# A change to a kernel

A Trainium2 kernel in raw Bass. Each change is traced through the code before it is run; then its result is given, and at the end why.

## The inputs

From the reference program:

~~~python
kernel_name = 'mk_macaron_d1_jaxref_r8_2928b3'
~~~

The reference program's inputs, by name, type and shape:

~~~text
L0_attn_hidden_states: float32 [8, 256, 128]
L0_attn_Wq: float32 [128, 128]
L0_attn_Wk: float32 [128, 128]
L0_attn_Wv: float32 [128, 128]
L0_attn_conv_q: float32 [128, 4]
L0_attn_conv_k: float32 [128, 4]
L0_attn_conv_v: float32 [128, 4]
L0_attn_Wb: float32 [128, 4]
L0_attn_fir_s: float32 [128, 3]
L0_attn_fir_m: float32 [128, 15]
L0_attn_fir_l: float32 [128, 64]
L0_attn_gW1: float32 [2688, 256]
L0_attn_gb1: float32 [256]
L0_attn_gW2: float32 [256, 20]
L0_attn_gb2: float32 [20]
L0_attn_log_tau: float32 [4]
L0_attn_eps_logit: float32 [4, 5]
L0_attn_norm_w: float32 [32]
L0_attn_Wo: float32 [128, 128]
L0_ffn_w1_w: float32 [512, 128]
L0_ffn_w1_s: float32 [512]
L0_ffn_w2_w: float32 [512, 128]
L0_ffn_w2_s: float32 [512]
L0_ffn_h1_w: float32 [512, 512]
L0_ffn_h1_s: float32 [512]
L0_ffn_h2_w: float32 [512, 512]
L0_ffn_h2_s: float32 [512]
L0_ffn_w3_w: float32 [128, 512]
L0_ffn_w3_s: float32 [128]
~~~

## The kernel

This version passes the check below. Parts that the changes do not touch are left out, as marked.

~~~python
from contextlib import ExitStack
import concourse.bass as bass
from concourse import mybir
ALU = mybir.AluOpType
ACT = mybir.ActivationFunctionType
AX_X = mybir.AxisListType.X
F32 = mybir.dt.float32
F32R = mybir.dt.float32r
B, L, D, H, P = 8, 256, 128, 4, 5
DH = D // H
HID = 512
KT = HID // 128
TILE = 512
NT = B * L // TILE
NCH = L // DH
TAPS = 4
PAD = 4
HIST, WIN = 64, 96
LN_EPS, L2_EPS, RMS_EPS = 1e-5, 1e-6, 1e-5
HB, G = DH // 2, 2
NRING = 4
SPLIT = 11
def ffn_steps(f):
    last = f == 1
    s = [] if last else [("in", f, 0), ("in", f, 1), ("scan", f, 0)]
    s += [("mean", f, 0), ("mean", f, 1)]
    s += [("turn", 2, 1)] if last else [("flag", f, 0), ("scan", f, 1)]
    s += [("var", f, 0), ("var", f, 1)]
    for a in range(0, NT, 2):
# ... lines 30 to 33 left out
        elif more:
            s += [("gate", 2, 2), ("gate", 2, 3), ("up", f, a), ("logit", 2, 2), ("logit", 2, 3), ("up", f, b)]
        else:
            s += [("up", f, a)] + ([("out", f, 0), ("out", f, 1)] if last else []) + [("up", f, b)]
# ... lines 38 to 52 left out
FIR_ORDER = (0, 1, 4, 5, 8, 9, 12, 13, 10, 11, 14, 15, 2, 3, 6, 7)
def sums(q):
    return [(k, 2, q) for k in ("r1", "r2", "r3")]
def att_steps():
# ... lines 57 to 59 left out
              ("var", 2, t + 2), ("sumsq", 2, t)]
    s += [("qkv", 2, 2), ("gram", 2, 0), ("lmat", 2, 0), ("window", 2, 4), ("window", 2, 5), ("sumsq", 2, 2),
          ("qkv", 2, 3), ("solve", 2, 0), ("window", 2, 6), ("window", 2, 7), ("sumsq", 2, 3)]
    fir = [("fir", 2, i) for i in FIR_ORDER]
    s += fir[0:4] + [("gram", 2, 1), ("lmat", 2, 1), ("solve", 2, 2), ("xt", 2, 0)]
    s += [("token", 2, i) for i in (0, 1, 4, 5, 8, 9)] + fir[4:6]
    s += [("token", 2, i) for i in (2, 3, 6, 7, 10, 11)] + fir[6:8]
    s += [("window", 2, i) for i in range(8, 16)]
    for k in range(4):
        s += [("yy", 2, k), fir[8 + k]]
    s += [("turn4", 2, 0), ("sq", 2, 0), ("turn4", 2, 1), ("sq", 2, 1)] + sums(0) + [("sq", 2, 2)] + sums(1)
    s += [("sq", 2, 3), ("aq", 2, 0), fir[12], ("r1", 2, 2), ("aq", 2, 1), fir[13], ("r2", 2, 2), ("r3", 2, 2), ("sq", 2, 4),
          ("aq", 2, 2), fir[14], ("r1", 2, 3), ("aq", 2, 3), fir[15], ("r2", 2, 3), ("r3", 2, 3)]
    s += [("bo", 2, b) for b in range(4)] + [("sq", 2, 5)] + sums(4) + [("sq", 2, 6), ("xt", 2, 1)]
    ahead = [("yy", 2, k) for k in range(4, 8)] + [("aq", 2, k) for k in range(4, 8)]
    between = {1: [("r1", 2, 5)], 2: [("r2", 2, 5)], 3: [("r3", 2, 5)], 4: [("numbers", 2, 0)],
               5: [("r1", 2, 6)], 6: [("r2", 2, 6)], 7: [("r3", 2, 6)]}
    s += [("first", 2, 0)]
    for n in range(1, NCH):
        s += [("rec", 2, n), ahead[n - 1]] + between[n]
    s += [("turn3", 2, 0), ("sq", 2, 7), ("aq", 2, 7), ("bo", 2, 4), ("bo", 2, 5), ("bo", 2, 6)]
    s += sums(7) + [("turn", 2, 0), ("bo", 2, 7), ("sq", 2, 8), ("first", 2, 1), ("gate", 2, 0), ("gate", 2, 1)]
    half = [None] + [("rec", 2, NCH + n) for n in range(1, NCH)]
    s += sums(8) + [half[1], ("logit", 2, 0), half[2], ("logit", 2, 1),
                    ("lturn", 2, 0), half[3], ("soft", 2, 0), ("round", 2, 0), half[4], ("prob", 2, 0), ("mul", 2, 0),
                    half[5], ("addmix", 2, 0), ("mul", 2, 1), ("add", 2, 1), ("osq", 2, 1),
                    half[6], ("rms", 2, 0), half[7], ("scale", 2, 0), ("turn3", 2, 1), ("sq", 2, 9), ("wo", 2, 0), ("wo", 2, 1)]
    s += sums(9)
    return s
STEPS = ffn_steps(0) + att_steps() + ffn_steps(1)
RING_A = {"in": 1, "flag": 1, "gsum": 1, "up": KT, "hid1": KT, "hid2": KT, "out": 1, "qkv": 4, "window": 1, "token": 1, "fir": 1,
          "yy": 1, "bo": 1, "gate": 2, "logit": 1, "addmix": 1}
RING_D = {"mean": 1, "var": 1, "up": KT, "down": 1, "sumsq": 2, "gram": H, "aq": 1, "rec": 1,
          "wo": 1}
def ring_of(step):
    kind, _, i = step
    return RING_A.get(kind, 0), RING_D.get(kind, 0)
def before(kinds, weight=lambda s: 1):
    out, n = {}, 0
    for s in STEPS:
        out[s] = n
        if s[0] in kinds:
            n += weight(s)
    return out, n
ANY = {s[0] for s in STEPS}
A_AT, _ = before(ANY, lambda s: ring_of(s)[0])
D_AT, _ = before(ANY, lambda s: ring_of(s)[1])
LAYERS = ("up", "hid1", "hid2")
SET_AT, _ = before(LAYERS)
USED_AT, _ = before(("hid1", "hid2", "down"))
USERS = [s for s in STEPS if s[0] in ("hid1", "hid2", "down")]
NORM_AT, _ = before(("mean",))
VAR_AT, _ = before(("var",))
UP_AT, _ = before(("up",))
STATS = ((4, 0), (0, 0), (1, 0), (2, 0), (4, 1), (0, 1), (1, 1), (3, 0), (2, 1), (3, 1))
LAST_STAT = (7, 9)
FILL = {("up", 1, 1): [("lturn", 1)], ("up", 1, 2): [("soft", 1)], ("hid1", 0, 0): [("prob", 1)], ("hid1", 0, 1): [("mul", 2)],
        ("hid1", 0, 3): [("mul", 3)], ("hid1", 1, 0): [("add", 2)], ("hid1", 1, 1): [("osq", 2), ("add", 3)],
        ("hid1", 1, 3): [("osq", 3), ("rms", 1)], ("hid2", 0, 1): [("scale", 1)], ("hid2", 1, 1): [("wo", 2), ("wo", 3)]}
V = dict(s1=0, s2=4, g1=8, g2=12, s3=16, norm=17, ltau=18, gb2=19, gb1=20, epsl=22,
         atau=28, gbt=28, etau=29, eeps=30, lntau=35, s3h=36, itau=37, eps=38, rest=43, l2eps=44, lneps=45, rmseps=46,
         mtau=47, rt0=55, epsd=48)
NVEC = 27
ARENA = 38912
AO = dict(qs=0, ny=8960, kn=16384, vb=18432, kq=20480, ln=30208, vpad=34816,
          vk=0, bo=0, yu=4096, lmat0=32768, tinv0=33792, lmat1=6144, tinv1=7168, ssb=22016, alt=8192, vt0=24576, vt1=16384, aq1=19968, xt=14336, paths=24576,
          sq=36864, st=34816, stt=4096, hid=6144, lg=8192, pl=10240, small=12288,
          osq=23552, oc=36864)
def program(nc, d, out):
    ctx = ExitStack()
    with ctx:
        def sb(name, shape, dt=F32, c=ctx):
            return c.enter_context(nc.sbuf_tensor(name, shape, dt))
        def sem(name):
            return ctx.enter_context(nc.semaphore(name))
        ps_a = [ctx.enter_context(nc.psum_tensor(f"ps_a{i}", [128, 512], F32)) for i in range(NRING)]
        ps_d = ctx.enter_context(nc.psum_tensor("ps_d", [128, NRING, 512], F32))
        x_t = sb("x_t", [128, B * L])
        ident = sb("ident", [128, 128])
        mean_w = sb("mean_w", [128, 128])
        cent_w = sb("cent_w", [128, 128])
        head_w = sb("head_w", [128, 128])
        mask = sb("mask", [128, 2, DH])
        eye = sb("eye", [128, DH])
        gate_x = sb("gate_x", [128, 2, 2 * D], F32R)
        gate_s = sb("gate_s", [128, 2 * D])
        gate_2 = sb("gate_2", [128, 2, 128])
        wo_w = sb("wo_w", [128, D])
        low_max = sb("low_max", [128, 3])
# ... lines 149 to 155 left out
        c1 = ExitStack()
        w_f = [sb("w_f0", [128, 5632], F32R, c1)]
        conv_w = sb("conv_w", [128, 2, 13, 128], F32R, c1)
        acts = [sb("acts0", [128, 3, 2, KT, TILE], F32R, c1)]
        ghbuf = sb("ghbuf0", [128, 6, TILE], F32, c1)
        w_in = [sb("w_in0", [128, 5632], F32, c1), wst_1]
        sb("gap0", [128, AO["ln"] - 29952], F32, c1)
        ln_0 = sb("ln0", [128, 8, TILE], F32, c1)
        g_rows = sb("g_rows", [128, 2, P, 2 * D], F32, c1)
        sb("gap1", [128, ARENA - 36864], F32, c1)
        iobuf_0 = sb("iobuf0", [128, 4, 4, 128], F32, c1)
        xn_f = [sb("xn0", [128, 2, 2, TILE], F32R, c1)]
        c1.close()
        c2 = ExitStack()
        arena = sb("arena", [128, ARENA], F32, c2)
        xnp = sb("xnp", [128, 2, B, PAD + L], F32R, c2)
        c2.close()
        c3 = ExitStack()
        acts.append(sb("acts1", [128, 3, 2, KT, TILE], F32R, c3))
        sb("small1", [128, AO["xt"] - AO["small"]], F32, c3)
        w_f.append(sb("w_f1", [128, 5632], F32R, c3))
        gbuf_1 = sb("gbuf1", [128, 4, TILE], F32, c3)
        sb("gap2", [128, 512], F32, c3)
        hbuf_1 = sb("hbuf1", [128, 2, TILE], F32, c3)
        fin = sb("fin", [128, 2, TILE], F32, c3)
        sb("paths1", [128, AO["st"] - AO["paths"]], F32, c3)
        xn_1 = sb("xn1", [128, 2, 2, TILE], F32R, c3)
        iobuf_1 = sb("iobuf1", [128, 3, 4, 128], F32, c3)
        xn_f.append(xn_1)
        c3.close()
        def at(name, *shape):
            n = 1
            for s in shape:
                n *= s
            v = arena[:, AO[name]:AO[name] + n]
            if len(shape) == 1:
                return v
            names = "abcdef"[:len(shape)]
            return v.rearrange(f"p ({' '.join(names)}) -> p {' '.join(names)}", **dict(zip(names, shape)))
        def ln_bufs(f):
            if f == 1:
                v = at("paths", G, P, 2, TILE)
                return {k: v[:, 1, 1 + i] for i, k in enumerate(("xc", "sq", "y", "u"))}
            v = {0: ln_0, 2: at("ln", 8, TILE)}[f]
            return {k: v[:, 2 * i:2 * i + 2, :] for i, k in enumerate(("xc", "sq", "y", "u"))}
        gbuf = [ghbuf[:, 0:4], gbuf_1]
        hbuf = [ghbuf[:, 4:6], hbuf_1]
        store = [iobuf_1[:, i] for i in range(3)] + [wst_1[:, 5632:6144].rearrange("p (j c) -> p j c", j=4)]
        kq = at("kq", 2, 16, 128)
        kn = at("kn", 16, 128)
        vb = at("vb", 16, 128)
        vpad = at("vpad", B, HIST + L)
        vt = [at(f"vt{g}", 128, 32) for g in range(G)]
        alt = [at("alt", G, H, NCH, 3, DH)[:, 1 - g] for g in range(G)]
        xt = at("xt", G, H, NCH, DH)
        vk = at("vk", G, H, NCH, 2, DH)
        yu = at("yu", G, H, NCH, 2 * DH)
        bo = at("bo", G, NCH, 4, 2, DH)
        s_sb = at("ssb", G, 4, DH)
        aqs = (at("alt", G * H * NCH, 3, DH)[:, :, 0].rearrange("p (b n x) t -> p b n x t", b=4, n=NCH),
               at("aq1", 4, NCH, 2, DH))
        lmat, tinv = ([at(f"{name}{g}", DH, DH) for g in range(G)] for name in ("lmat", "tinv"))
        tmp_d, tmp_p = (at("xt", G, DH * DH)[:, g, 0:256] for g in range(G))
        pall = at("paths", G, P, DH, DH)[:, ::-1].rearrange("p g a t c -> p a g t c")
        paths = [pall[:, p] for p in range(P)]
        st = at("st", G, DH, 32)
        st_t = at("stt", B * L)
        hid = at("hid", 2, 2, TILE)
        pl = [at("pl", DH, 32), at("osq", DH, 32)]
        o_sq = at("osq", DH, DH)
        o_c = at("oc", 2 * TILE)
        sm = at("small", 1536)
        qs = at("qs", 10, TILE)
        sq_p = at("sq", 2, DH, DH)
        lg = [at("lg", 2 * TILE), at("paths", G, P, 2 * TILE)[:, 1, 0]]
        names = ("ld_x ld_x2 ld_up ld_hid ld_vec ld_proj ld_gate ld_late ld_w2 ld_t0 ld_t1 st_out "
                 "consts eps_set mask_done ld_h1 low_seen up_round h1_round hid_round w2_round conv_round vec_act "
                 "pe_a act_a pe_d dve_d dve_lo act_hi act_sq act_t dve_xn xn_pad pad_zero "
                 "act_ss act_nt dve_nrm eye_done l_turned pool_inv inv_done path4 state act_l nums summed act_osq "
                 "st_zero act_stat dve_stat act_norm path3 st_turned ld_h2 act_exp dve_sub mixed dve_ms act_rms "
                 "o_turned dve_step act_step pool_step").split()
        S = {n: sem(n) for n in names}
        x_dram = d["x"].rearrange("(a j p) c -> a p j c", j=4, p=128)
        out_dram = out.rearrange("(a j p) c -> a p j c", j=4, p=128)
        tflat = toep[:, :, :, :, :].rearrange("p a h d x -> p (a h d x)")
        taps = tflat[:, 0:1536]
        proj = tflat[:, 1536:2048].rearrange("p (i n) -> p i n", i=4)
        conv_s = tflat[:, 2048:2048 + 13 * 128].rearrange("p (i n) -> p i n", i=13)
        gx_s = tflat[:, 3712:3968]
# ... lines 245 to 249 left out
        ms, var, rt, t2 = (sm[:, 704 + 32 * k:736 + 32 * k] for k in range(4))
        ny = at("ny", 4, TILE)
        def low_halves(lo, hi):
            return w_in[0][:, lo:hi].bitcast(mybir.dt.int16).rearrange("p (n x) -> p n x", x=2)[:, :, 0]
        def vc(name, i=0, n=1):
            return vec[:, V[name] + i:V[name] + i + n]
        def tile(ap, t):
            return ap[:, t * TILE:(t + 1) * TILE]
        def tile2(ap, g):
            return ap[:, 2 * g * TILE:2 * (g + 1) * TILE]
        def chunked(ap, t):
            g, o = t // 2, 64 * (t % 2)
            return ap[:, NCH * g:NCH * g + NCH, o:o + 64].rearrange("p n (b t) -> p b n t", b=2)
        def plain(ap):
            return ap.rearrange("p (b n t) -> p b n t", b=2, n=NCH)
        def x_ready(e, f, t):
            if f == 0:
                e.wait_ge(S["act_a"], A_AT[("in", 0, t)] + 1)
            elif f == 2:
                e.wait_ge(S["dve_d"], D_AT[("down", 0, t)] + 1)
            else:
                e.wait_ge(S["dve_d"], D_AT[("wo", 2, t)] + 1)
        def part_entry(e, f):
            if f == 2:
                e.wait_ge(S["dve_d"], D_AT[("down", 0, NT - 1)] + 1)
                e.wait_ge(S["act_a"], A_AT[("gsum", 0, 1)] + 1)
                e.wait_ge(S["conv_round"], 1)
        def set_free(e, j):
            if j >= 3:
                user = USERS[j - 3]
                if user[0] == "down":
                    e.wait_ge(S["pe_d"], D_AT[user] + 1)
                else:
                    e.wait_ge(S["pe_a"], A_AT[user] + KT)
        ENTRY = {("qkv", 2, 0): 2}
        def load_weights(e, stage, first, second, rest):
            e.dma_start(stage[:, 0:512], d["w1"]).then_inc(first, 16)
            e.dma_start(stage[:, 512:1024], d["w2"]).then_inc(first, 16)
            for k, o in (("h1", 1024), ("h2", 3072)):
                e.dma_start(stage[:, o:o + 2048].rearrange("p (k n) -> p k n", k=KT),
                            d[k].rearrange("(k p) n -> p k n", p=128)).then_inc(second if k == "h1" else rest, 16)
            e.dma_start(stage[:, 5120:5632].rearrange("p (k n) -> p k n", k=KT),
                        d["w3"].rearrange("(k p) n -> p k n", p=128)).then_inc(rest, 16)
        def load_toep(e, grp):
            for h in range(H):
                rows = bass.AP(d["fir"].tensor, d["fir"].offset + (4 * h + grp) * 384 * 8, [[24, WIN], [8, WIN], [1, 8]])
                e.dma_start(toep[0:WIN, grp % 2, h], rows).then_inc(S[f"ld_t{grp % 2}"], 16)
        blk = ctx.enter_context(nc.Block())
        @blk.sync
        def _(e):
# ... lines 300 to 306 left out
            e.dma_start(gx_s, d["gW1"][0:D, :]).then_inc(S["ld_proj"], 16)
            e.dma_start(gate_2[:, :, :], d["gW2"].rearrange("(k p) n -> p k n", p=128)).then_inc(S["ld_late"], 16)
            e.dma_start(wo_w[:, :], d["Wo"]).then_inc(S["ld_late"], 16)
            for pair in range(2):
# ... lines 311 to 331 left out
        def _(e):
            step = [0]
            def own(ins):
                step[0] += 1
                ins.then_inc(S["pool_step"], 1)
                e.wait_ge(S["pool_step"], step[0])
# ... lines 338 to 361 left out
            own(e.memset(xnp[:, 0, :, 0:PAD].bitcast(F32), 0.0))
            e.memset(xnp[:, 1, :, 0:PAD].bitcast(F32), 0.0).then_inc(S["xn_pad"], 1)
            part_entry(e, 2)
            own(e.memset(vpad[:, :, 0:HIST], 0.0))
# ... lines 366 to 383 left out
            e.wait_ge(S["pe_a"], A_AT[("window", 2, 15)] + 1)
            e.memset(st[:, :, :, 4 * P:32], 0.0).then_inc(S["st_zero"], 1)
        @blk.scalar
        def _(e):
            step = [0]
            def own(ins):
                step[0] += 1
                ins.then_inc(S["act_step"], 1)
            def settle():
                e.wait_ge(S["act_step"], step[0])
# ... lines 394 to 396 left out
            def numbers():
                e.wait_ge(S["ld_vec"], 16)
                own(e.activation(vc("atau"), vc("ltau"), ACT.Abs))
                settle()
                own(e.activation(vc("etau"), vc("atau"), ACT.Exp, scale=-1.0))
                own(e.activation(vc("eeps", 0, P), vc("epsl", 0, P), ACT.Exp, scale=-1.0))
                settle()
                e.activation(vc("lntau"), vc("etau"), ACT.Ln, bias=1.0).then_inc(S["vec_act"], 1)
            def squares(q):
                p, g = STATS[q]
                if q >= 2:
                    e.wait_ge(S["dve_stat"], q - 1)
                if p == 4:
                    e.wait_ge(S["path4"], G)
                if p == 3:
                    e.wait_ge(S["path3"], g + 1)
                e.activation(sq_p[:, q % 2], paths[p][:, g], ACT.Square).then_inc(S["act_stat"], 1)
            def preload(table):
                settle()
                own(e.activation(vc("rt0"), vc("lneps"), table))
# ... lines 417 to 429 left out
            for s in STEPS:
# ... lines 431 to 436 left out
                if kind == "in":
                    e.wait_ge(S["pe_a"], a + 1)
                    e.activation(tile(x_t, i), bank[:, :], ACT.Copy).then_inc(S["act_a"], 1)
                    if s == ("in", 0, 1):
                        e.wait_ge(S["ld_up"], 32)
                        e.activation(w_f[0][:, 0:1024], w_in[0][:, 0:1024], ACT.Copy).then_inc(S["up_round"], 1)
                elif kind == "gsum":
                    r = slice(64 * i, 64 * i + 64)
                    e.wait_ge(S["pe_a"], a + 1)
                    e.activation(gate_s[r, :], bank[r, 0:2 * D], ACT.Copy).then_inc(S["act_a"], 1)
                elif kind == "mean":
# ... lines 448 to 450 left out
                    e.wait_ge(S["pe_d"], dd + 1)
                    e.activation(lnb[f]["sq"][:, i % 2], ps_d[:, dd % NRING], ACT.Square).then_inc(S["act_sq"], 1)
                elif kind == "var":
                    e.wait_ge(S["pe_d"], dd + 1)
                    own(e.activation(lnb[f]["y"][:, i % 2], ps_d[:, dd % NRING], ACT.Abs_reciprocal_sqrt,
                                     bias=vc("lneps")))
                    settle()
                    e.activation(lnb[f]["sq"][:, i % 2], lnb[f]["y"][:, i % 2], ACT.Square, scale=0.5 ** 0.5).then_inc(S["act_t"], 1)
                    if s == ("var", 0, 1):
                        own(e.activation(vc("rt0"), vc("lneps"), ACT.Silu))
                        e.wait_ge(S["ld_h1"], 16)
                        e.activation(w_f[0][:, 1024:3072], w_in[0][:, 1024:3072], ACT.Copy).then_inc(S["h1_round"], 1)
                elif kind == "up":
                    j = SET_AT[s]
# ... lines 465 to 467 left out
                    for m in range(KT + 1):
                        if m < KT:
                            gi = KT * j + m
                            e.wait_ge(S["pe_a"], a + m + 1)
                            if gi >= 4:
                                e.wait_ge(S["dve_lo"], gi - 3)
                            e.activation(gbuf[f][:, gi % 4], ps_a[(a + m) % NRING][:, :], ACT.Silu,
                                         scale=vc("s1", m)).then_inc(S["act_a"], 1)
                        if m:
# ... lines 477 to 484 left out
                elif kind == "gram":
                    e.wait_ge(S["dve_nrm"], NT * (i + 1) // 2)
                    for h in range(H):
                        e.wait_ge(S["pe_d"], dd + h + 1)
                        e.activation(alt[i][:, h, :, 0], ps_d[:, (dd + h) % NRING].rearrange(
                            "p (n a t) -> p n a t", n=NCH, a=2)[:, :, 0], ACT.Copy).then_inc(S["act_l"], 1)
                elif kind in ("hid1", "hid2"):
                    j = SET_AT[s]
                    set_free(e, j)
                    for m in range(KT):
# ... lines 495 to 497 left out
                        e.wait_ge(S["dve_lo"], gi - 3)
                        src = ps_a[(a + m) % NRING]
                        e.activation(gbuf[f][:, gi % 4], src[:, :], ACT.Gelu, scale=sc).then_inc(S["act_step"], 1)
                        step[0] += 1
                        e.activation(acts[f][:, j % 3, 0, m], src[:, :], ACT.Gelu, scale=sc).then_inc(S["act_a"], 1)
                        for k, n in FILL.get((kind, i, m), ()) if f else ():
                            late(k, n)
                elif kind == "qkv":
# ... lines 506 to 510 left out
                    for w in range(4):
                        e.wait_ge(S["pe_a"], a + w + 1)
                        src = ps_a[(a + w) % NRING][:, :]
                        if w == 2:
                            e.activation(vpad[:, 2 * i:2 * i + 2, HIST:HIST + L],
# ... lines 516 to 523 left out
                elif kind == "sumsq":
                    for w in range(2):
                        y = ny[:, 2 * w + i % 2]
                        e.wait_ge(S["pe_d"], dd + w + 1)
                        own(e.activation(y, ps_d[:, (dd + w) % NRING], ACT.Abs_reciprocal_sqrt, bias=vc("l2eps")))
                        settle()
                        e.activation(qs[:, 6 + 2 * w + i % 2], y, ACT.Square, scale=0.5 ** 0.5).then_inc(S["act_nt"], 1)
# ... lines 531 to 548 left out
                elif kind == "yy":
                    e.wait_ge(S["pe_a"], a + 1)
                    e.activation(yu[:, i // 4, i % 4].rearrange("p n c -> p (n c)"), bank[:, :], ACT.Copy
                                 ).then_inc(S["act_a"], 1)
                elif kind == "bo":
                    e.wait_ge(S["pe_a"], a + 1)
                    e.activation(bo[:, i // 4, :, i % 4].rearrange("p n x c -> p n (x c)"),
                                 bank[:, :].rearrange("p (n c) -> p n c", n=NCH), ACT.Copy).then_inc(S["act_a"], 1)
                elif kind == "sq":
                    squares(i)
                    if i == LAST_STAT[0]:
                        preload(ACT.Sqrt)
                elif kind == "turn":
                    e.wait_ge(S["dve_stat"], LAST_STAT[i] + 1)
                    e.activation(st[:, i, :, 3:4 * P:4], st[:, i, :, 1:4 * P:4], ACT.Sqrt).then_inc(S["act_norm"], 1)
                    preload(ACT.Abs_reciprocal_sqrt if i else ACT.Gelu)
                elif kind == "round":
                    e.wait_ge(S["ld_w2"], 32)
                    e.wait_ge(S["ld_h2"], 48)
                    e.activation(w_f[1][:, :], w_in[1][:, 0:5632], ACT.Copy).then_inc(S["w2_round"], 1)
                elif kind == "gate":
                    if i >= 2:
                        e.wait_ge(S["pe_a"], A_AT[("logit", 2, i - 2)] + 1)
                    for m in range(2):
                        e.wait_ge(S["pe_a"], a + m + 1)
                        e.activation(hid[:, i % 2, m], ps_a[(a + m) % NRING][:, :], ACT.Gelu,
                                     bias=vc("gb1", m)).then_inc(S["act_a"], 1)
                    if i == 3:
                        preload(ACT.Silu)
                elif kind == "logit":
                    if i == 0:
                        e.wait_ge(S["nums"], 1)
                    if i == 2:
                        e.wait_ge(S["o_turned"], 1)
                    e.wait_ge(S["pe_a"], a + 1)
                    e.activation(tile(lg[i // 2], i % 2), bank[:, :], ACT.Identity, bias=vc("gbt"), scale=vc("itau")
                                 ).then_inc(S["act_a"], 1)
                    if i == 1:
                        preload(ACT.Exp)
                elif kind == "addmix":
                    e.wait_ge(S["pe_a"], a + 1)
                    src = bank[:, :].rearrange("p (t c) -> p t c", c=DH)
                    own(e.activation(paths[0][:, i, 0:HB], src, ACT.Copy))
                    e.activation(o_sq[:, 0:HB], src, ACT.Square).then_inc(S["act_a"], 1)
                elif kind in ("soft", "osq", "rms"):
                    late(kind, i)
                elif kind == "out":
# ... lines 596 to 599 left out
        def _(e):
            def take_a(n):
                if n >= NRING:
                    e.wait_ge(S["act_a"], n - NRING + 1)
                return ps_a[n % NRING]
            def take_d(n):
                if n >= NRING:
                    e.wait_ge(S["dve_d"], n - NRING + 1)
                return ps_d[:, n % NRING]
            any_low = {}
            def if_low(which, layer, s):
                if which not in any_low:
                    n = ("up", "hid1", "hid2").index(which)
                    e.wait_ge(S["act_a"], A_AT[("flag", 0, n)] + 1)
                    any_low[which] = e.value_load(low_any[0:1, n:n + 1], min_val=0, max_val=2 ** 23)
                with e.If(any_low[which] > 0):
                    layer(s, True)
                with e.If(any_low[which] < 1):
                    layer(s, False)
            def products(bank, f, r, acts_hi, acts_lo, low, start, stop):
                hi, lo = (acts_hi.bitcast(F32), acts_lo.bitcast(F32)) if low else (acts_hi, acts_lo)
                w = w_in[f][:, r] if low else w_f[f][:, r]
                e.matmul(bank, w, hi, start=start, stop=False)
                return e.matmul(bank, w, lo, start=False, stop=stop)
            def up(s, low):
                kind, f, i = s
                x = xn_f[f][:, i % 2]
                for m in range(KT):
                    for bank, o, done in ((take_a(A_AT[s] + m)[:, :], 0, "pe_a"), (take_d(D_AT[s] + m), 512, "pe_d")):
                        r = slice(o + 128 * m, o + 128 * m + 128)
                        products(bank, f, r, x[:, 0], x[:, 1], low, True, True).then_inc(S[done], 1)
            def down(s, low):
                kind, f, i = s
                c, bank = USED_AT[s], take_d(D_AT[s])
                x = acts[f][:, c % 3]
                for k in range(KT):
                    e.wait_ge(S["dve_lo"], KT * c + k + 1)
                    r = slice(5120 + 128 * k, 5120 + 128 * k + 128)
                    last = products(bank, f, r, x[:, 0, k], x[:, 1, k], low, k == 0, k == KT - 1)
                last.then_inc(S["pe_d"], 1)
            def hidden(s, low):
                kind, f, i = s
                a, c = A_AT[s], USED_AT[s]
                o = 1024 if kind == "hid1" else 3072
                for m in range(KT):
                    bank = take_a(a + m)
                    for k in range(KT):
                        if m == 0:
                            e.wait_ge(S["dve_lo"], KT * c + k + 1)
                        r = slice(o + 512 * k + 128 * m, o + 512 * k + 128 * m + 128)
                        last = products(bank[:, :], f, r, acts[f][:, c % 3, 0, k], acts[f][:, c % 3, 1, k], low,
                                        k == 0, k == KT - 1)
                    last.then_inc(S["pe_a"], 1)
                    if s == ("hid2", 1, 1) and m == 1:
                        wo(2)
                        wo(3)
            def wo(i):
                e.wait_ge(S["o_turned"], i // 2 + 1)
                e.matmul(take_d(D_AT[("wo", 2, i)]), wo_w[:, :], tile(o_c, i % 2), start=True, stop=True).then_inc(S["pe_d"], 1)
            e.wait_ge(S["consts"], 1)
            for s in STEPS:
                kind, f, i = s
                a, dd = A_AT[s], D_AT[s]
                if kind == "in":
                    e.wait_ge(S["ld_x" if i < 2 else "ld_x2"], 32)
                    bank = take_a(a)
                    for j in range(4):
                        last = e.transpose(bank[:, 128 * j:128 * j + 128], iobuf_0[:, i, j, :], ident[:, :])
                    last.then_inc(S["pe_a"], 1)
                elif kind == "gsum":
                    bank = take_a(a)
                    e.wait_ge(S["ld_gate"], 32 * (i + 1))
                    e.wait_ge(S["mask_done"], 1)
                    for p in range(P):
                        for h2 in range(2):
                            r = slice(64 * i + 32 * h2, 64 * i + 32 * h2 + 32)
                            last = e.matmul(bank[r, 0:2 * D], pick[:, 16 - 4 * p:48 - 4 * p], g_rows[:, h2, p],
                                            start=p == 0, stop=p == P - 1)
                    last.then_inc(S["pe_a"], 1)
                elif kind == "mean":
                    x_ready(e, f, i)
                    e.matmul(take_d(dd), cent_w[:, :], tile(x_t, i), start=True, stop=True
                             ).then_inc(S["pe_d"], 1)
                elif kind == "var":
                    e.wait_ge(S["act_sq"], NORM_AT[("mean", f, i)] + 1)
                    e.matmul(take_d(dd), mean_w[:, :], lnb[f]["sq"][:, i % 2], start=True, stop=True
                             ).then_inc(S["pe_d"], 1)
                elif kind == "up":
                    if i == 0:
                        e.wait_ge(S["w2_round" if f else "up_round"], 1)
                    e.wait_ge(S["dve_xn"], VAR_AT[("var", f, i)] + 1)
                    if_low("up", up, s)
                elif kind in ("hid1", "hid2"):
                    if s == ("hid1", 0, 0):
                        e.wait_ge(S["h1_round"], 1)
                    if s == ("hid2", 0, 0):
                        e.wait_ge(S["hid_round"], 1)
                    if_low(kind, hidden, s)
                elif kind == "flag":
                    e.wait_ge(S["low_seen"], i + 1)
                    e.matmul(take_a(a)[:, 0:1], mean_w[:, :], low_max[:, i:i + 1], start=True, stop=True
                             ).then_inc(S["pe_a"], 1)
                elif kind == "down":
                    if_low("hid2", down, s)
                elif kind == "qkv":
                    if i == 0:
                        e.wait_ge(S["xn_pad"], 1)
                    e.wait_ge(S["dve_xn"], VAR_AT[("var", 2, i)] + 1)
                    for w in range(4):
                        bank = take_a(a + w)[:, :].rearrange("p (b t) -> p b t", b=2)
                        todo = [(w * TAPS + j, 1 + j) for j in range(TAPS)] if w < 3 else [(12, PAD)]
                        todo = [(ww, o, hw, hx) for ww, o in todo for hw, hx in ((0, 0), (0, 1), (1, 0))]
                        for n, (ww, o, hw, hx) in enumerate(todo):
                            last = e.matmul(bank, conv_w[:, hw, ww], xnp[:, hx, 2 * i:2 * i + 2, o:o + L],
                                            start=n == 0, stop=n == len(todo) - 1)
                        last.then_inc(S["pe_a"], 1)
                elif kind == "sumsq":
                    for w in range(2):
                        e.wait_ge(S["act_ss"], 2 * i + w + 1)
                        e.matmul(take_d(dd + w), head_w[:, :], qs[:, 6 + 2 * w + i % 2], start=True, stop=True
                                 ).then_inc(S["pe_d"], 1)
                elif kind in ("window", "token"):
# ... lines 722 to 725 left out
                    if kind == "window" and i % 4 == 0:
                        e.wait_ge(S["act_a"], A_AT[("qkv", 2, i // 4)] + 3)
                    bank = take_a(a)
                    for w in range(4):
                        if kind == "window":
# ... lines 731 to 736 left out
                elif kind == "gram":
                    e.wait_ge(S["dve_nrm"], NT * (i + 1) // 2)
                    for h in range(H):
                        bank = take_d(dd + h)
                        r = slice(32 * h, 32 * h + 32)
                        for n in range(NCH):
                            for b in range(4):
                                c = slice(32 * b, 32 * b + 32)
                                last = e.matmul(bank[c, 64 * n:64 * n + 64].rearrange("p (a t) -> p a t", a=2),
                                                kn[r, NCH * i + n, c], kq[r, :, NCH * i + n, c],
                                                start=True, stop=True)
                        last.then_inc(S["pe_d"], 1)
                elif kind == "fir":
# ... lines 750 to 752 left out
                    if i % 2 == 0:
                        e.wait_ge(S[f"ld_t{grp % 2}"], 64 * (3 - grp // 2 if half else 1 + grp // 2))
                    bank = take_a(a)
                    for c4 in range(4):
                        dl = 4 * (i % 2) + c4
                        for h in range(H):
                            last = e.matmul(bank[32 * h:32 * h + 32, WIN * c4:WIN * c4 + WIN],
                                            vt[half][0:WIN, DH * h + 8 * grp + dl, :], toep[0:WIN, grp % 2, h, :, dl],
                                            start=True, stop=True)
                    last.then_inc(S["pe_a"], 1)
                elif kind == "yy":
                    g, h = i // 4, i % 4
                    e.wait_ge(S["inv_done"], g + 1)
                    e.wait_ge(S["act_a"], A_AT[("token", 2, 11)] + 1)
                    bank = take_a(a)
                    for n in range(NCH):
                        for b in range(4):
                            r = slice(32 * b, 32 * b + 32)
                            last = e.matmul(bank[r, 64 * n:64 * n + 64], xt[r, g, h, n],
                                            vk[r, g, h, n].rearrange("p x c -> p (x c)"), start=True, stop=True)
                    last.then_inc(S["pe_a"], 1)
                elif kind in ("aq", "bo"):
                    g, b = i // 4, i % 4
                    e.wait_ge(S["act_a"], A_AT[("yy", 2, 4 * g + 3)] + 1)
                    bank, r = take_d(dd) if kind == "aq" else take_a(a), slice(32 * b, 32 * b + 32)
                    for n in range(1 if kind == "aq" else 0, NCH):
                        for h in range(H):
                            c, o = slice(32 * h, 32 * h + 32), DH if kind == "aq" else 0
                            last = e.matmul(bank[c, 64 * n:64 * n + 64], yu[r, g, h, n, o:o + DH],
                                            alt[g][r, h, n, 1:3].rearrange("p x c -> p (x c)"), start=True, stop=True)
                    last.then_inc(S["pe_d" if kind == "aq" else "pe_a"], 1)
                elif kind == "rec":
                    g, n = i // NCH, i % NCH
                    if n == 1:
                        e.wait_ge(S["dve_d"], D_AT[("aq", 2, 4 * g + 3)] + 1)
                    e.wait_ge(S["state"], (NCH - 1) * g + n)
                    bank = take_d(dd)
                    for b in range(4):
                        for h in range(H):
                            r = slice(32 * h, 32 * h + 32)
                            last = e.matmul(bank[r, 64 * b:64 * b + 64].rearrange("p (x t) -> p x t", x=2), s_sb[r, g, b],
                                            aqs[g][r, b, n], start=True, stop=True)
                    last.then_inc(S["pe_d"], 1)
                elif kind == "gate":
                    e.wait_ge(S["st_turned"], i // 2 + 1)
                    for m in range(2):
                        c = slice(128 * m, 128 * m + 128)
                        bank = take_a(a + m)[:, :]
                        for n, (hw, hx) in enumerate(((0, 0), (0, 1), (1, 0))):
                            e.matmul(bank.rearrange("p (b t) -> p b t", b=2), gate_x[:, hw, c],
                                     xnp[:, hx, 2 * i:2 * i + 2, PAD:PAD + L], start=n == 0, stop=False)
                        e.matmul(bank, gate_s[:, c], tile(st_t, i), start=False, stop=True).then_inc(S["pe_a"], 1)
                elif kind == "logit":
                    bank = take_a(a)[:, :]
                    if i == 0:
                        e.wait_ge(S["ld_late"], 32)
                    for m in range(2):
                        e.wait_ge(S["act_a"], A_AT[("gate", 2, i)] + m + 1)
                        last = e.matmul(bank, gate_2[:, m, :], hid[:, i % 2, m], start=m == 0, stop=m == 1)
                    last.then_inc(S["pe_a"], 1)
                elif kind == "addmix":
                    e.wait_ge(S["mixed"], 1)
                    bank = take_a(a)[:, :].rearrange("p (t c) -> p t c", c=DH)
                    for p in range(P):
                        last = e.matmul(bank, ident[:, :], paths[p][:, i, 0:HB], start=p == 0, stop=p == P - 1)
                    last.then_inc(S["pe_a"], 1)
                elif kind == "wo" and i < 2:
                    wo(i)
                elif kind == "out":
                    e.wait_ge(S["dve_d"], D_AT[("down", 1, i)] + 1)
                    bank = take_a(a)
                    for j in range(4):
                        last = e.transpose(bank[:, 128 * j:128 * j + 128], fin[:, i % 2, 128 * j:128 * j + 128], ident[:, :])
                    last.then_inc(S["pe_a"], 1)
        @blk.vector
        def _(e):
            step = [0]
            def own(ins):
                step[0] += 1
                ins.then_inc(S["dve_step"], 1)
            def settle():
                e.wait_ge(S["dve_step"], step[0])
            def numbers():
                e.wait_ge(S["vec_act"], 1)
                own(e.tensor_scalar(vc("mtau"), vc("ltau"), 0.0, 0.5, ALU.max, ALU.add))
                own(e.tensor_scalar(vc("epsd", 0, P), vc("eeps", 0, P), 1.0, 5.0, ALU.add, ALU.mult))
                settle()
                own(e.tensor_tensor(vc("mtau"), vc("mtau"), vc("lntau"), ALU.add))
                own(e.reciprocal(vc("eps", 0, P), vc("epsd", 0, P)))
# ... lines 842 to 847 left out
            def projections():
# ... lines 849 to 853 left out
                own(e.tensor_copy(conv_s[:, 12], proj[:, 3]))
                own(e.tensor_copy(gate_x[:, 0], gx_s))
                settle()
                own(e.tensor_copy(conv_w[:, 0], conv_s))
                own(e.tensor_tensor(gate_x[:, 1], gx_s, gate_x[:, 0].bitcast(F32), ALU.subtract))
                settle()
                e.tensor_tensor(conv_w[:, 1], conv_s, conv_w[:, 0].bitcast(F32), ALU.subtract
# ... lines 861 to 863 left out
            def refine(bank, half_y2, y, centred, src, eps, out, shape, done, freed):
                own(e.scalar_tensor_tensor(out=half_y2, in0=bank, scalar=eps, in1=half_y2, op0=ALU.add, op1=ALU.mult))
                e.scalar_tensor_tensor(out=src, in0=centred, scalar=-1.0, in1=y, op0=ALU.mult, op1=ALU.mult
                                       ).then_inc(S["dve_d"], done)
                e.wait_ge(S["dve_d"], freed)
                settle()
                for o, h, v in zip(out, shape(half_y2), shape(src)):
                    own(e.scalar_tensor_tensor(out=o, in0=h, scalar=1.5, in1=v, op0=ALU.subtract, op1=ALU.mult))
            def late(kind, i):
                if kind == "wo":
                    dd = D_AT[("wo", 2, i)]
                    e.wait_ge(S["pe_d"], dd + 1)
                    e.tensor_tensor(tile(x_t, i), tile(x_t, i), ps_d[:, dd % NRING], ALU.add).then_inc(S["dve_d"], 1)
                elif kind == "lturn":
                    e.wait_ge(S["act_a"], A_AT[("logit", 2, 2 * i + 1)] + 1)
                    own(e.transpose(pl[i].rearrange("p t c -> p (t c)"),
                                    lg[i].rearrange("p (x t) -> p t x", t=DH)))
                    settle()
                elif kind == "soft":
                    lo5 = pl[i][:, :, 0:P]
                    own(e.tensor_reduce(mx, lo5, AX_X, ALU.max))
                    settle()
# ... lines 886 to 922 left out
                elif kind == "scale":
# ... lines 924 to 935 left out
                    e.transpose(o_c.rearrange("p (x t) -> p t x", t=DH), paths[0][:, i].rearrange("p t c -> p (t c)")
                                ).then_inc(S["o_turned"], 1)
            def substitute(first, last):
                for j in range(first, last):
                    k = DH - 1 - j
# ... lines 941 to 950 left out
            for s in STEPS:
# ... lines 952 to 999 left out
                elif kind == "scan":
                    lo, hi = ((0, 1024), (1024, 3072), (3072, 5632))[i]
                    e.wait_ge(S[("ld_up", "ld_h1", "ld_hid")[i]], (32, 16, 32)[i])
                    e.tensor_reduce(low_max[:, i:i + 1], low_halves(lo, hi), AX_X, ALU.max,
                                    apply_absolute_value=True).then_inc(S["low_seen"], 1)
                    if i == 2:
                        e.tensor_copy(w_f[0][:, 3072:5632], w_in[0][:, 3072:5632]).then_inc(S["hid_round"], 1)
                elif kind in ("hid1", "hid2"):
                    j = SET_AT[s]
# ... lines 1009 to 1083 left out
                elif kind == "first":
                    e.wait_ge(S["act_a"], A_AT[("bo", 2, 4 * i + 3)] + 1)
                    e.transpose(s_sb[:, i].rearrange("p b c -> p (b c)"), bo[:, i, 0, :, 1]).then_inc(S["state"], 1)
                elif kind == "rec":
                    g, n = i // NCH, i % NCH
# ... lines 1089 to 1092 left out
                    if n < NCH - 1:
                        e.wait_ge(S["dve_d"], dd + 1)
                        e.transpose(s_sb[:, g].rearrange("p b c -> p (b c)"), bo[:, g, n, :, 1]).then_inc(S["state"], 1)
                elif kind == "turn3":
                    e.wait_ge(S["dve_d"], dd)
                    e.transpose(paths[3][:, i].rearrange("p t c -> p (t c)"),
                                bo[:, i, :, :, 0].rearrange("p n b t -> p t b n")).then_inc(S["path3"], 1)
                elif kind in ("r1", "r2", "r3"):
                    p, g = STATS[i]
# ... lines 1102 to 1116 left out
                elif kind == "turn":
# ... lines 1118 to 1120 left out
                    e.transpose(tile2(st_t, i).rearrange("p (x t) -> p t x", t=DH),
                                st[:, i].rearrange("p t c -> p (t c)")).then_inc(S["st_turned"], 1)
                elif kind == "numbers":
                    numbers()
# ... lines 1125 to 1128 left out
_OUT = (B * L, D)
def lay_out(x):
    import numpy as np
    def cols(name):
        return np.asarray(x[name]).reshape(-1, 128).T
# ... lines 1134 to 1142 left out
    vec = [cols("L0_ffn_w1_s"), cols("L0_ffn_w2_s"), cols("L0_ffn_h1_s"), cols("L0_ffn_h2_s"), cols("L0_ffn_w3_s"),
           np.tile(a["L0_attn_norm_w"], H)[:, None], np.repeat(a["L0_attn_log_tau"], DH)[:, None],
# ... lines 1145 to 1155 left out
def kernel(**inputs):
    import concourse.bacc as bacc
    from concourse.bass_utils import run_bass_kernel_spmd
    nc = bacc.Bacc("TRN2", target_bir_lowering=False, num_devices=1)
    arrays = lay_out(inputs)
    d = {k: nc.dram_tensor("in_" + k, v.shape, mybir.dt.from_np(v.dtype), kind="ExternalInput").ap() for k, v in arrays.items()}
    out = nc.dram_tensor("y", _OUT, F32, kind="ExternalOutput").ap()
    program(nc, d, out)
    r = run_bass_kernel_spmd(nc, [{"in_" + k: v for k, v in arrays.items()}], core_ids=[0])
    return r.results[0]["y"].reshape(B, L, D)
~~~

## The check

Each version is built for the chip and then run in the instruction-level simulator with its race detector on. The run must end, and the outputs must be finite and agree with the reference within bounds. A version can fail by a data race, a semaphore race, a deadlock, NaN or inf, wrong values, a read of memory that it has not written, or a refusal by the build. The simulator fills memory that was never written with NaN and refuses most reads of bytes that still belong to an earlier tile.

## Change 1, to the kernel above

~~~diff
--- before.py
+++ after.py
@@ -78,7 +78,7 @@
     for n in range(1, NCH):
         s += [("rec", 2, n), ahead[n - 1]] + between[n]
     s += [("turn3", 2, 0), ("sq", 2, 7), ("aq", 2, 7), ("bo", 2, 4), ("bo", 2, 5), ("bo", 2, 6)]
-    s += sums(7) + [("turn", 2, 0), ("bo", 2, 7), ("sq", 2, 8), ("first", 2, 1), ("gate", 2, 0), ("gate", 2, 1)]
+    s += sums(7) + [("turn", 2, 0), ("sq", 2, 8), ("gate", 2, 0), ("gate", 2, 1), ("bo", 2, 7), ("first", 2, 1)]
     half = [None] + [("rec", 2, NCH + n) for n in range(1, NCH)]
     s += sums(8) + [half[1], ("logit", 2, 0), half[2], ("logit", 2, 1),
                     ("lturn", 2, 0), half[3], ("soft", 2, 0), ("round", 2, 0), half[4], ("prob", 2, 0), ("mul", 2, 0),
@@ -123,7 +123,7 @@
 ARENA = 38912
 AO = dict(qs=0, ny=8960, kn=16384, vb=18432, kq=20480, ln=30208, vpad=34816,
           vk=0, bo=0, yu=4096, lmat0=32768, tinv0=33792, lmat1=6144, tinv1=7168, ssb=22016, alt=8192, vt0=24576, vt1=16384, aq1=19968, xt=14336, paths=24576,
-          sq=36864, st=34816, stt=4096, hid=6144, lg=8192, pl=10240, small=12288,
+          sq=36864, st=34816, stt=4096, hid=6144, hid0=16384, lg=8192, pl=10240, small=12288,
           osq=23552, oc=36864)
 def program(nc, d, out):
     ctx = ExitStack()
@@ -220,7 +220,7 @@
         paths = [pall[:, p] for p in range(P)]
         st = at("st", G, DH, 32)
         st_t = at("stt", B * L)
-        hid = at("hid", 2, 2, TILE)
+        hid = [at("hid0", 2, 2, TILE), at("hid", 2, 2, TILE)]
         pl = [at("pl", DH, 32), at("osq", DH, 32)]
         o_sq = at("osq", DH, DH)
         o_c = at("oc", 2 * TILE)
@@ -571,7 +571,7 @@
                         e.wait_ge(S["pe_a"], A_AT[("logit", 2, i - 2)] + 1)
                     for m in range(2):
                         e.wait_ge(S["pe_a"], a + m + 1)
-                        e.activation(hid[:, i % 2, m], ps_a[(a + m) % NRING][:, :], ACT.Gelu,
+                        e.activation(hid[i // 2][:, i % 2, m], ps_a[(a + m) % NRING][:, :], ACT.Gelu,
                                      bias=vc("gb1", m)).then_inc(S["act_a"], 1)
                     if i == 3:
                         preload(ACT.Silu)
@@ -653,6 +653,10 @@
                     if s == ("hid2", 1, 1) and m == 1:
                         wo(2)
                         wo(3)
+            def keep_warm(bank, n):
+                for _ in range(n):
+                    e.matmul(bank.rearrange("p (b t) -> p b t", b=2), gate_x[:, 0, 0:128], xnp[:, 0, 0:2, PAD:PAD + L],
+                             start=True, stop=True)
             def wo(i):
                 e.wait_ge(S["o_turned"], i // 2 + 1)
                 e.matmul(take_d(D_AT[("wo", 2, i)]), wo_w[:, :], tile(o_c, i % 2), start=True, stop=True).then_inc(S["pe_d"], 1)
@@ -687,6 +691,9 @@
                 elif kind == "up":
                     if i == 0:
                         e.wait_ge(S["w2_round" if f else "up_round"], 1)
+                        if f == 0:
+                            for _ in range(20):
+                                e.matmul(take_a(a)[:, :], w_f[0][:, 0:128], w_f[0][:, 0:512], start=True, stop=True)
                     e.wait_ge(S["dve_xn"], VAR_AT[("var", f, i)] + 1)
                     if_low("up", up, s)
                 elif kind in ("hid1", "hid2"):
@@ -794,6 +801,8 @@
                                             aqs[g][r, b, n], start=True, stop=True)
                     last.then_inc(S["pe_d"], 1)
                 elif kind == "gate":
+                    if i % 2 == 0:
+                        keep_warm(take_a(a)[:, :], 8)
                     e.wait_ge(S["st_turned"], i // 2 + 1)
                     for m in range(2):
                         c = slice(128 * m, 128 * m + 128)
@@ -808,15 +817,18 @@
                         e.wait_ge(S["ld_late"], 32)
                     for m in range(2):
                         e.wait_ge(S["act_a"], A_AT[("gate", 2, i)] + m + 1)
-                        last = e.matmul(bank, gate_2[:, m, :], hid[:, i % 2, m], start=m == 0, stop=m == 1)
+                        last = e.matmul(bank, gate_2[:, m, :], hid[i // 2][:, i % 2, m], start=m == 0, stop=m == 1)
                     last.then_inc(S["pe_a"], 1)
                 elif kind == "addmix":
+                    keep_warm(take_a(a)[:, :], 7)
                     e.wait_ge(S["mixed"], 1)
                     bank = take_a(a)[:, :].rearrange("p (t c) -> p t c", c=DH)
                     for p in range(P):
                         last = e.matmul(bank, ident[:, :], paths[p][:, i, 0:HB], start=p == 0, stop=p == P - 1)
                     last.then_inc(S["pe_a"], 1)
                 elif kind == "wo" and i < 2:
+                    if i == 0:
+                        keep_warm(take_d(dd), 12)
                     wo(i)
                 elif kind == "out":
                     e.wait_ge(S["dve_d"], D_AT[("down", 1, i)] + 1)
~~~

### Trace

1. The hunks in order.
- `att_steps`: the order becomes `turn 0, sq 8, gate 0, gate 1, bo 7, first 1`. This affects A_AT and the `ps_a` ring.
- `AO`: adds `hid0=16384`.
- `hid` becomes a list: `hid[0]` at 16384 and `hid[1]` at 6144, 2048 floats each.
- ScalarE's gate writes `hid[i // 2][:, i % 2, m]`.
- New `keep_warm(bank, n)`: n matmuls of `gate_x[:, 0, 0:128]` with `xnp[:, 0, 0:2, PAD:PAD+L]`, no increment.
- PE `("up", 0, 0)`: 20 matmuls of `w_f[0]` into ring bank a.
- PE gate: 8 warm matmuls for i = 0 and 2.
- PE logit reads `hid[i // 2]`.
- PE addmix: 7 warm matmuls. PE wo 0: 12 into `take_d(dd)`.

2. Why hid had to move. `bo 7` reads `yu[r, 1, h, n, 0:32]` and `alt[1]`. `yu` starts at 4096 with 2·4·8·64 = 4096 floats, so g=1 is 6144..8192, exactly the old `hid`. Gates 0 and 1 now precede `bo 7`. Do they damage yu[1]? They write `hid[0]` at 16384..18432, so no. `alt[1]` is `at("alt")[:, 0]`, 8192..11264. Who writes there before bo 7? `lg[0]` (8192..9216) is written by ScalarE's logit 0, which waits for a `pe_a` count from a PE matmul issued after bo 7. The Trainium skill's tensor engine page says matmuls complete in program order. `pl[0]` at 10240 is written after both logits.

3. Who owned 16384..18432 before? `kn` fills 16384..18432; `vt1` is 128·32 = 4096 floats, 16384..20480. `xt` ends at 14336 + 2048 = 16384, and `aq1` begins at 19968. Both are clear. The gram matmuls read `kn` and precede the `window 8..15` steps. The last reads of `vt[1]` are fir steps; `fir[15]` precedes every `bo`. ScalarE's gate 0 waits `pe_a >= a + 1`, a count reached only after all these PE reads. The new write is ordered behind them.

4. Who writes 16384..18432 next? In the c3 layout acts1 takes 0..12288, small1 to 14336, and w_f1 14336..19968. So `hid[0]` lies under `w_f[1]`, written by ScalarE's `round`. Can round overtake the logit reads? Steps run logit 0, logit 1, lturn, rec, soft, round. ScalarE's logit 1 waits `pe_a` for its matmul, after both reads of `hid[0][:, 0]` and `hid[0][:, 1]`. ScalarE is a strict FIFO, so round follows. Closed by `e.wait_ge(S["pe_a"], a + 1)` in logit.

5. Group 1: gates 2 and 3 write `hid[1]` at 6144..8192. For i=2, `i // 2 = 1` and `i % 2 = 0`; the logit uses the same index. The retained wait on logit i−2 lies after bo 7 in PE order, so yu[1] is no longer read. Their relation to acts1 set 1 (4096..8192) is unchanged.

6. Ring trace, with gate 0 at a: gate 0 has a and a+1, gate 1 has a+2 and a+3, bo 7 has a+4, logit 0 a+5, logit 1 a+6, addmix a+7. ScalarE handles the same `STEPS`, so its `act_a` counts match. `bo 7` uses gate 0's first bank and take_a waits `act_a >= a + 1`, reached when ScalarE has read it. The five moved entries total the same as before, so later numbers are unchanged.

7. Does the order deadlock? PE gate 0 waits `st_turned >= 1`. VectorE's turn needs ScalarE's turn, which waits `dve_stat >= 8`, supplied by `sums(7)`, all ahead of the gates. ScalarE then does sq 8 (`dve_stat >= 7`, already met) and the gates. PE does bo 7, ScalarE copies it, and VectorE's `first 1` raises `state` from 7 to 8 (first 0 gives 1, rec n=1..6 give 6). PE's rec g=1, n=1 waits 7·1 + 1 = 8. No step needs a later one.

8. Does `turn` overwrite something a later bo 7 reads? `tile2(st_t, 0)` is 4096..5120, inside yu[0] (4096..6144). bo 7 reads only g=1. Group 0's readers bo 0..3 were observed by VectorE in first 0, and aq 0..3 precede the PE rec matmuls it consumed.

9. keep_warm operands. `gate_x` and `xnp` are both F32R; shapes are 128x128 and [128, 2, 256], with output [128, 2, 256] in one bank, as in the gate matmul itself. Are they written before the earlier point, ahead of the `st_turned` wait? `qkv 0` read `xnp[:, hx, 0:2]` after `dve_xn` and `xn_pad`, and its offset 4 covers PAD:PAD+L. `gate_x[:, 0]` is copied and settled on VectorE before `conv_w`, whose rounding precedes the convolution inputs used by qkv; the trailing lines of projections are left out. By gate 0, PE has also passed VectorE waits well beyond that point (`state`, `inv_done`).

10. Is `xnp` alive at addmix, wo 0 and gate 2? It starts at 38912; c3 runs to 34816 + 2048 (xn1) + 1536 (iobuf1) = 38400. Disjoint. `gate_x` has its own persistent tensor.

11. Are warm writes to PSUM safe? Gate 0: `take_a(a)` waits `act_a >= a - 3`, so the bank's previous reader is finished; ScalarE reads the new contents only after `pe_a >= a + 1`. The real group begins with `start=n == 0`, overwriting all 512 columns. addmix: bank a+7 was gate 1's second bank, and the wait requires its evacuation; the real first matmul covers 16·32 = 512 columns with start. No open accumulation group shares either bank, so cleared bits harm nothing. Missing increments are harmless because later same-engine matmuls carry them.

12. wo 0: the four preceding D entries are rec n=4..7 of group 1, so dd shares rec 4's bank. `take_d` waits `dve_d >= dd - 3`, rec 4's entry. Part of the VectorE rec code is left out, but the original `take_d` relied on the same count. The warm loop now runs before `o_turned`; does it touch `o_c`? It reads only gate_x and xnp. Then `wo(0)` overwrites the bank with start=True.

13. up 0: `up_round >= 1` follows ScalarE's write of `w_f[0][:, 0:1024]`, so columns 0:128 and 0:512 are written and rounded to F32R. The output is 512 floats, one bank. `take_a(a)` is the call that `up` itself makes for m=0; here a is 3, below `NRING`, so it waits for nothing, and no earlier entry used this bank. Both branches of `if_low` then issue start=True to this bank before `pe_a` rises. Loading w_h1 at 1024..3072 is disjoint. Later arena writers over w_f0 follow `part_entry`, beyond the down matmuls.

14. sq 8 comes before the gates as before, and its sq_p slot 0 has `dve_stat >= 7`, covering q=6. The `rt0` preloads keep their relative order; bo 7's Copy merely follows Gelu work.

15. Forecast: no fault is found. The riskiest access is `hid[0]` under `vt1` and `w_f[1]`: gate's `pe_a` wait closes the front, logit 1's `pe_a` wait followed by round on ScalarE closes the back. The extra matmuls write only banks already reclaimed by take_a or take_d and are overwritten. The version is expected to pass; the remaining risk is in left-out lines.

Verdict before the run: it passes the check (chance of passing: 88 in 100).

### Result

The version passed the check. It also gave the right result on a Trainium2 chip.

## Why change 1 passed

A near version failed with a data race:

~~~text
RaceCondition: Single-core race (core 0)
WRITE(arena) without proper synchronization with prior op READ(arena) which is PE instruction #2057, but this WRITE is only synchronized with PE instructions through #2047.
Prior Instruction I-4228 :  PE Matmult out=[dt.float32@ps_a0_set+16384:[[512, 32], [1, 64]]] in=[dt.float32@arena_set+3744544:[[38912, 32], [1, 64]], dt.float32@arena_set+3742208:[[38912, 32], [1, 32]]] start_tensor_calc=True stop_tensor_calc=True tile_size=(32, 32) tile_position=(96, 32) 
[cut]
~~~

From that version to this one:

~~~diff
--- before.py
+++ after.py
@@ -124,5 +124,5 @@
 AO = dict(qs=0, ny=8960, kn=16384, vb=18432, kq=20480, ln=30208, vpad=34816,
           vk=0, bo=0, yu=4096, lmat0=32768, tinv0=33792, lmat1=6144, tinv1=7168, ssb=22016, alt=8192, vt0=24576, vt1=16384, aq1=19968, xt=14336, paths=24576,
-          sq=36864, st=34816, stt=4096, hid=6144, lg=8192, pl=10240, small=12288,
+          sq=36864, st=34816, stt=4096, hid=6144, hid0=16384, lg=8192, pl=10240, small=12288,
           osq=23552, oc=36864)
 def program(nc, d, out):
@@ -221,5 +221,5 @@
         st = at("st", G, DH, 32)
         st_t = at("stt", B * L)
-        hid = at("hid", 2, 2, TILE)
+        hid = [at("hid0", 2, 2, TILE), at("hid", 2, 2, TILE)]
         pl = [at("pl", DH, 32), at("osq", DH, 32)]
         o_sq = at("osq", DH, DH)
@@ -572,5 +572,5 @@
                     for m in range(2):
                         e.wait_ge(S["pe_a"], a + m + 1)
-                        e.activation(hid[:, i % 2, m], ps_a[(a + m) % NRING][:, :], ACT.Gelu,
+                        e.activation(hid[i // 2][:, i % 2, m], ps_a[(a + m) % NRING][:, :], ACT.Gelu,
                                      bias=vc("gb1", m)).then_inc(S["act_a"], 1)
                     if i == 3:
@@ -818,5 +818,5 @@
                     for m in range(2):
                         e.wait_ge(S["act_a"], A_AT[("gate", 2, i)] + m + 1)
-                        last = e.matmul(bank, gate_2[:, m, :], hid[:, i % 2, m], start=m == 0, stop=m == 1)
+                        last = e.matmul(bank, gate_2[:, m, :], hid[i // 2][:, i % 2, m], start=m == 0, stop=m == 1)
                     last.then_inc(S["pe_a"], 1)
                 elif kind == "addmix":
~~~

The fragile point is the `("gate", 2, 0)`, `("gate", 2, 1)` steps now standing ahead of `("bo", 2, 7)`. The only count that the printed code makes the ScalarE write of gate 0 or gate 1 await is `e.wait_ge(S["pe_a"], a + m + 1)`, at most a+4 counted from gate 0's a, while `bo 7` signals a+5. So the gates' target must not overlap what `bo 7` reads. `hid0=16384` with `hid[i // 2][:, i % 2, m]` ensures that: the write falls in 16384..18432, and `bo 7` reads `yu[1]` at 6144..8192.

The near version kept `hid` at 6144. Its message decodes with 38912 floats per partition: 3742208 − 96·38912 = 6656, which is `yu[96:, 1, 1, 0]`, and 3744544 gives 8992, inside `alt[1]` at h=1, n=0. That read is `bo 7` with b=3, h=1, n=0. Gate 0 with m=1 writes 6656..7168. If instruction numbers run matmul by matmul, #2047 is the last matmul of that gate half and #2057 is the second of `bo 7`, so the writer is likely gate 0, m=1; the message does not name it.

At the back, `logit 1` waits for its matmul on ScalarE before `round` overwrites 16384..18432 through `w_f[1]`. The rule comes from the code and the message.

The trace in hindsight. The forecast was right. Steps 2 to 4 decided it: `yu[1]` is 6144..8192, exactly the old `hid`, and the new home is free between `vt1`/`kn` and `w_f[1]`. Recounting the layouts, ring offsets (`bo 7` at a+4, addmix at a+7), the `state` count of 8 and the `take_d` bank of rec 4 gives the same numbers. Steps 9 and 12 rested partly on left-out lines of `projections` and VectorE's rec; the pass settles both for the simulator, and the correct chip result agrees. Step 2 explained in advance the hazard that the near run shows.

To carry over. When a step list is reordered so that a writer runs ahead of a reader, compute the address ranges of both and compare the semaphore count the writer waits for with the count the reader signals.
